# A change to a kernel

A Trainium2 kernel in Tile for eight cores. Each change is traced through the code before it is run; then its result is given, and at the end why.

## The inputs

From the reference program:

~~~python
kernel_name = 'mk_adj_preln_d2_adj_r2_8fb99b'
~~~

The reference program's inputs, by name, type and shape, before any split over the cores:

~~~text
x: bfloat16 [2048, 256]
adj: bfloat16 [2048, 2048]
L0_gnn_W_sa: bfloat16 [256, 256]
L0_gnn_a_sa: bfloat16 [1, 512]
L0_gnn_W_gcnb: bfloat16 [256, 256]
L0_gnn_b_gcnb: bfloat16 [256]
L0_gnn_Wa: bfloat16 [1, 512]
L0_gnn_ba: bfloat16 [1]
L0_gnn_Wb: bfloat16 [1, 512]
L0_gnn_bb: bfloat16 [1]
L1_gnn_weight: bfloat16 [256, 256]
L1_gnn_bias: bfloat16 [256]
L1_gnn_node_w: bfloat16 [256, 1]
L1_gnn_edge_w: bfloat16 [256, 256]
~~~

## The kernel

This version passes the check below.

~~~python
from concourse import mybir
from concourse.masks import make_identity
A = mybir.AluOpType
F = mybir.ActivationFunctionType
E = mybir.EngineType
f32 = mybir.dt.float32
bf = mybir.dt.bfloat16
X = mybir.AxisListType.X
NEG = -9000000000000000.0
def input_shard_spec():
    eight = ("core_a", "core_b", "hbm")
    return {"x": (eight, None), "adj": (eight, None)}
def kernel(tc, ins, outs):
    with tc.manual_schedule(engines={E.PE, E.DVE, E.Activation, E.Pool, E.SP}):
        emit(tc, ins, outs)
def emit(tc, ins, outs):
    nc = tc.nc
    out = outs[0]
    V, S, G, T = nc.vector, nc.scalar, nc.gpsimd, nc.tensor
    sp, ac = nc.sync, nc.scalar
    with tc.sbuf_pool(name="sb", bufs=1) as sb, tc.sbuf_pool(name="wk", bufs=2) as wk, tc.psum_pool(
        name="ps", bufs=1
    ) as ps:
        def bank(b, shape, dt, name):
            return ps.tile(list(shape), dt, name=name, offset=2048 * b)
        def late(dma, after):
            tc.add_manual_dep(
                dma.ins,
                after.ins.name,
                mybir.DependencyInfo(mybir.DependencyClass.Sync, mybir.DependencyReason.DATA),
                reason="keep the DMA engines free for the exchange",
            )
        sra = sb.tile([128, 8, 2], f32, name="sra")
        h0a = [sb.tile([128, 8, 256], bf, name=f"h0a{t}") for t in range(2)]
        hwa = [sb.tile([128, 8, 258], bf, name=f"hwa{t}") for t in range(2)]
        kTa = [sb.tile([128, 8, 256], bf, name=f"kTa{t}") for t in range(2)]
        supa = [sb.tile([128, 8, 129], f32, name=f"supa{t}") for t in range(2)]
        oa = [sb.tile([128, 8, 256], bf, name=f"oa{t}") for t in range(2)]
        xb = sb.tile([128, 2, 256], bf, name="xb")
        sp.dma_start(out=xb[:], in_=ins["x"][:, :].rearrange("(t p) d -> p t d", p=128))
        Wsa = sb.tile([128, 2, 256], bf, name="Wsa")
        sp.dma_start(out=Wsa[:], in_=ins["L0_gnn_W_sa"][:, :].rearrange("(k p) h -> p k h", p=128))
        rowA = sb.tile([4, 128], bf, name="rowA")
        sp.dma_start(out=rowA[:], in_=ins["L0_gnn_a_sa"][:, :].rearrange("o (r c) -> (o r) c", c=128))
        adj = sb.tile([128, 2, 2048], bf, name="adj")
        adjv = ins["adj"][:, :].rearrange("(t p) j -> p t j", p=128)
        for h in range(2):
            sp.dma_start(out=adj[:, :, h * 1024 : h * 1024 + 1024], in_=adjv[:, :, h * 1024 : h * 1024 + 1024])
        rowB = sb.tile([10, 128], bf, name="rowB")
        sp.dma_start(out=rowB[0:4, :], in_=ins["L0_gnn_Wa"][:, :].rearrange("o (r c) -> (o r) c", c=128))
        sp.dma_start(out=rowB[4:8, :], in_=ins["L0_gnn_Wb"][:, :].rearrange("o (r c) -> (o r) c", c=128))
        sp.dma_start(out=rowB[8:10, :], in_=ins["L1_gnn_node_w"][:, :].rearrange("(r c) o -> (r o) c", c=128))
        brow = sb.tile([128, 258], bf, name="brow")
        G.memset(brow[:], 0.0)
        row0 = sb.tile([128, 128], bf, name="row0")
        G.memset(row0[:], 0.0)
        G.memset(row0[0:1, :], 1.0)
        sp.dma_start(out=brow[0:1, 0:256], in_=ins["L0_gnn_b_gcnb"][:].unsqueeze(0))
        sp.dma_start(out=brow[0:1, 256:257], in_=ins["L0_gnn_ba"][:].unsqueeze(0))
        sp.dma_start(out=brow[0:1, 257:258], in_=ins["L0_gnn_bb"][:].unsqueeze(0))
        half = sb.tile([128, 2], f32, name="half")
        V.memset(half[:], -0.5)
        ones = sb.tile([128, 128], bf, name="ones")
        V.memset(ones[:], 1.0)
        onesf = sb.tile([128, 128], f32, name="onesf")
        V.memset(onesf[:], 1.0)
        tbl = sb.tile([128, 2], f32, name="tbl")
        S.activation(tbl[:], half[:], F.Exp)
        idn = sb.tile([128, 128], bf, name="idn")
        make_identity(nc, idn[:])
        cc_ctx = tc.collective(
            replica_groups=[list(range(8))],
            shared_outs=[t[:] for t in (sra, *h0a, *hwa, *kTa, *supa, *oa)],
            sems=11,
        )
        with cc_ctx as cc:
            def bcast(i, dst, src):
                inc = cc.remote_dma_broadcast_einops(dst, src, remote_sem=cc.sems[i], repeat="R p f -> S p R f")
                cc.wait_inc(cc.sems[i], inc, acquire=[dst])
                return cc.last_trigger
            def spin(dst, n):
                for _ in range(n):
                    T.matmul(dst, lhsT=ones[:], rhs=ones[:, 0:1].to_broadcast([128, 256]), start=True, stop=True)
            warm = bank(0, [128, 512], f32, "warm")
            spin(warm[:, 0:256], 11)
            st = sb.tile([128, 2, 6], f32, name="st")
            mv = sb.tile([128, 2, 2], f32, name="mv")
            ve = sb.tile([128, 2], f32, name="ve")
            r0 = sb.tile([128, 2], f32, name="r0")
            for t in range(2):
                V.bn_stats(st[:, t], xb[:, t])
            for t in range(2):
                V.bn_aggr(mv[:, t], st[:, t])
            V.tensor_scalar(ve[:], mv[:, :, 1], 1e-5, None, A.add)
            G.tensor_tensor(r0[:], ve[:], half[:], A.pow)
            hc = sb.tile([128, 2, 256], f32, name="hc")
            h0 = sb.tile([128, 2, 256], bf, name="h0")
            for t in range(2):
                V.tensor_scalar(hc[:, t], xb[:, t], mv[:, t, 0:1], 0.0, A.subtract, A.max)
            wtp = [bank(1 + 4 * hk, [128, 256], bf, f"wtp{hk}") for hk in range(2)]
            WsT = sb.tile([128, 2, 256], bf, name="WsT")
            for hk in range(2):
                for dk in range(2):
                    T.transpose(wtp[hk][:, dk * 128 : dk * 128 + 128], Wsa[:, dk, hk * 128 : hk * 128 + 128], idn[:])
                S.copy(WsT[:, hk], wtp[hk][:])
            ctp = bank(2, [128, 4], bf, "ctp")
            T.transpose(ctp[:], rowA[:], idn[0:4, 0:4])
            colA = sb.tile([128, 4], bf, name="colA")
            V.tensor_copy(colA[:], ctp[:])
            spin(warm[:, 0:256], 3)
            wrp = bank(3, [128, 256], f32, "wrp")
            for hk in range(2):
                T.matmul(
                    wrp[:],
                    lhsT=colA[:, 2 + hk : 3 + hk].to_broadcast([128, 128]),
                    rhs=WsT[:, hk],
                    start=hk == 0,
                    stop=hk == 1,
                )
            wlp = bank(6, [128, 2], f32, "wlp")
            for dk in range(2):
                for hk in range(2):
                    T.matmul(
                        wlp[:, dk : dk + 1],
                        lhsT=WsT[:, hk, dk * 128 : dk * 128 + 128],
                        rhs=colA[:, hk : hk + 1],
                        start=hk == 0,
                        stop=hk == 1,
                    )
            adjT = sb.tile([128, 16, 256], bf, name="adjT")
            adp = []
            def adj_tr(q):
                adp.append(bank((4, 1, 6, 7)[q], [128, 4, 256], bf, f"adp{q}"))
                for jj in range(4):
                    J = 2 * (4 * (q % 2) + jj) + q // 2
                    for t in range(2):
                        T.transpose(adp[q][:, jj, t * 128 : t * 128 + 128], adj[:, t, J * 128 : J * 128 + 128], idn[:])
            S.activation(h0[:, 0], hc[:, 0], F.Copy, scale=r0[:, 0:1])
            V.tensor_scalar(h0[:, 1], hc[:, 1], r0[:, 1:2], None, A.mult)
            raw = sb.tile([128, 2], f32, name="raw")
            srm = sb.tile([128, 2], f32, name="srm")
            whi = sb.tile([128, 2], bf, name="whi")
            wlo = sb.tile([128, 2], bf, name="wlo")
            for t in range(2):
                junk = wk.tile([128, 256], f32, name="junk")
                V.tensor_tensor_reduce(junk[:], hc[:, t], wrp[:], 1.0, 0.0, A.mult, A.add, raw[:, t : t + 1])
                if t == 0:
                    V.tensor_copy(whi[:], wlp[:])
            V.tensor_tensor(wlo[:], wlp[:], whi[:], A.subtract)
            V.tensor_tensor(srm[:], raw[:], r0[:], A.mult)
            bcast(0, sra[:], srm[:])
            for t in range(2):
                bcast(1 + t, h0a[t][:], h0[:, t])
            htp = bank(2, [128, 2, 256], bf, "htp")
            for t in (1, 0):
                for k in range(2):
                    T.transpose(htp[:, k, t * 128 : t * 128 + 128], h0[:, t, k * 128 : k * 128 + 128], idn[:])
            hT = sb.tile([128, 2, 256], bf, name="hT")
            S.copy(hT[:], htp[:])
            adj_tr(0)
            slp = bank(5, [128, 256], f32, "slp")
            n = 0
            for k in range(2):
                for w in (whi, wlo):
                    T.matmul(slp[:], lhsT=w[:, k : k + 1].to_broadcast([128, 128]), rhs=hT[:, k], start=n == 0, stop=n == 3)
                    n += 1
            bjo = sb.tile([128, 2], f32, name="bjo")
            S.activation(bjo[:], srm[:], F.Exp, scale=-0.01)
            slb = sb.tile([128, 256], f32, name="slb")
            S.copy(slb[:], slp[:])
            V.tensor_copy(adjT[:, 0:4], adp[0][:])
            hwp = bank(3, [128, 2, 256], f32, "hwp")
            for t in range(2):
                for k in range(2):
                    T.matmul(hwp[:, t], lhsT=hT[:, k, t * 128 : t * 128 + 128], rhs=Wsa[:, k], start=k == 0, stop=k == 1)
            adj_tr(1)
            ctb = bank(0, [128, 10], bf, "ctb")
            colB = sb.tile([128, 10], bf, name="colB")
            T.transpose(ctb[:], rowB[:], idn[0:10, 0:10])
            slc = bank(4, [128, 2], f32, "slc")
            for t in range(2):
                n = 0
                for k in range(2):
                    for w in (whi, wlo):
                        T.matmul(
                            slc[:, t : t + 1],
                            lhsT=hT[:, k, t * 128 : t * 128 + 128],
                            rhs=w[:, k : k + 1],
                            start=n == 0,
                            stop=n == 3,
                        )
                        n += 1
            adj_tr(2)
            adj_tr(3)
            hw = sb.tile([128, 2, 258], bf, name="hw")
            for c in range(2):
                G.tensor_copy(hw[:, :, 256 + c], bjo[:])
            for t in range(2):
                mark = S.activation(hw[:, t, 0:256], hwp[:, t], F.Copy, scale=bjo[:, t : t + 1])
            S.copy(colB[:], ctb[:])
            epb = sb.tile([128, 2], f32, name="epb")
            S.activation(epb[:], slc[:], F.Exp, scale=0.01)
            Wgx = sb.tile([128, 2, 258], bf, name="Wgx")
            late(sp.dma_start(out=Wgx[:, :, 0:256], in_=ins["L0_gnn_W_gcnb"][:, :].rearrange("(k p) h -> p k h", p=128)), mark)
            Ew = sb.tile([128, 2, 256], bf, name="Ew")
            sp.dma_start(out=Ew[:], in_=ins["L1_gnn_edge_w"][:, :].rearrange("(k p) h -> p k h", p=128))
            Wt = sb.tile([128, 2, 256], bf, name="Wt")
            sp.dma_start(out=Wt[:], in_=ins["L1_gnn_weight"][:, :].rearrange("(k p) h -> p k h", p=128))
            biasb = sb.tile([128, 256], bf, name="biasb")
            sp.dma_start(out=biasb[:], in_=ins["L1_gnn_bias"][:].partition_broadcast(128))
            ET = sb.tile([128, 16, 256], bf, name="ET")
            BIG = 1.0e9
            nms, zts = [], []
            def nm_g(g):
                nm = wk.tile([128, 4, 256], bf, name="nm")
                V.tensor_scalar(nm[:], adjT[:, g * 4 : g * 4 + 4], 0.0, BIG, A.is_equal, A.mult)
                nms.append(nm)
                zts.append(wk.tile([128, 4, 256], f32, name="zt", bufs=3))
            def sr_col(g, jj):
                return sra[:, 4 * (g % 2) + jj, g // 2 : g // 2 + 1]
            def z_g(g, lo, hi):
                for jj in range(lo, hi):
                    V.scalar_tensor_tensor(zts[g][:, jj], slb[:], sr_col(g, jj), nms[g][:, jj], A.add, A.max)
            zps = {}
            def z_pool_a(g, jj):
                zps[g] = wk.tile([128, 256], f32, name="zp")
                G.tensor_scalar(zps[g][:], slb[:], sr_col(g, jj), 0.0, A.add, A.max)
            def z_pool_b(g, jj):
                G.tensor_tensor(zts[g][:, jj], zps[g][:], nms[g][:, jj], A.add)
            def exp_g(g, lo=0, hi=4):
                S.activation(ET[:, g * 4 + lo : g * 4 + hi], zts[g][:, lo:hi], F.Exp, scale=-0.99)
            agg = [None, None]
            TT = sb.tile([128, 2, 256], bf, name="TT")
            def t_mm(ti, g):
                t = g // 2
                if g == 0:
                    agg[ti] = bank((0, 3)[ti], [128, 2, 128], f32, f"agg{ti}")
                for rr in range(4):
                    for k in range(2):
                        T.matmul(
                            agg[ti][:, k],
                            lhsT=h0a[t][:, 4 * (g % 2) + rr, k * 128 : k * 128 + 128],
                            rhs=adjT[:, g * 4 + rr, ti * 128 : ti * 128 + 128],
                            start=g == 0 and rr == 0 and k == 0,
                            stop=g == 3 and rr == 3 and k == 1,
                        )
            def t_ev(ti):
                S.copy(TT[:, :, ti * 128 : ti * 128 + 128], agg[ti][:])
            xbps = []
            def xb_bias(t):
                xbp = bank((2, 5)[t], [128, 258], f32, f"xbp{t}")
                xbps.append(xbp)
                T.matmul(xbp[:], lhsT=row0[:], rhs=brow[:], start=True, stop=False)
                for k in range(2):
                    T.matmul(
                        xbp[:, 256:258],
                        lhsT=hT[:, k, t * 128 : t * 128 + 128],
                        rhs=colB[:, 2 + k : 7 + k : 4],
                        start=False,
                        stop=False,
                    )
            xa = [None, None]
            def u_mm(ti, g):
                if g == 0:
                    xa[ti] = bank((1, 4)[ti], [128, 257], f32, f"xa{ti}")
                for rr in range(4):
                    T.matmul(
                        xa[ti][:],
                        lhsT=ET[:, g * 4 + rr, ti * 128 : ti * 128 + 128],
                        rhs=hwa[g // 2][:, 4 * (g % 2) + rr, 0:257],
                        start=g == 0 and rr == 0,
                        stop=g == 3 and rr == 3,
                    )
            def xb_mm(t):
                for k in range(2):
                    T.matmul(xbps[t][:], lhsT=TT[:, k, t * 128 : t * 128 + 128], rhs=Wgx[:, k], start=False, stop=k == 1)
            atts, xbss = [], []
            def att_t(t):
                att = sb.tile([128, 2], f32, name=f"att{t}")
                S.activation(att[:], xbps[t][:, 256:258], F.Tanh, scale=0.5)
                S.activation(att[:], att[:], F.Copy, scale=0.5, bias=0.5)
                atts.append(att)
                xbs = sb.tile([128, 256], f32, name=f"xbs{t}")
                S.activation(xbs[:], xbps[t][:, 0:256], F.Copy, scale=att[:, 1:2])
                xbss.append(xbs)
            nm_g(0)
            z_pool_a(1, 3)
            for t in range(2):
                bcast(3 + 7 * t, hwa[t][:], hw[:, t])
            z_g(0, 0, 1)
            V.tensor_copy(adjT[:, 4:8], adp[1][:])
            z_g(0, 1, 2)
            nm_g(1)
            z_g(0, 2, 4)
            xb_bias(0)
            xb_bias(1)
            t_mm(0, 0)
            t_mm(0, 1)
            z_pool_b(1, 3)
            z_pool_a(2, 3)
            S.copy(adjT[:, 8:12], adp[2][:])
            exp_g(0)
            S.copy(adjT[:, 12:16], adp[3][:])
            z_g(1, 0, 2)
            nm_g(2)
            z_g(1, 2, 3)
            t_mm(1, 0)
            t_mm(1, 1)
            z_pool_b(2, 3)
            z_pool_a(3, 3)
            exp_g(1)
            z_g(2, 0, 2)
            nm_g(3)
            z_g(2, 2, 3)
            t_mm(0, 2)
            t_mm(0, 3)
            z_pool_b(3, 3)
            t_ev(0)
            exp_g(2)
            z_g(3, 0, 3)
            u_mm(0, 0)
            u_mm(0, 1)
            exp_g(3, 0, 2)
            exp_g(3, 2, 4)
            V.tensor_scalar(epb[:], epb[:], 1e-5, None, A.mult)
            for k in range(2):
                V.tensor_copy(Wgx[:, k, 256:258], colB[:, k : 5 + k : 4])
            nmask = sb.tile([128, 2, 2048], bf, name="nmask")
            V.tensor_scalar(nmask[:, 0], adj[:, 0], 0.0, -NEG, A.is_le, A.mult)
            xh = sb.tile([128, 2, 256], f32, name="xh")
            V.tensor_scalar(xh[:], xb[:], 0.5, None, A.add)
            t_mm(1, 2)
            xb_mm(0)
            att_t(0)
            u_mm(0, 2)
            u_mm(0, 3)
            t_mm(1, 3)
            t_ev(1)
            etp = bank(6, [128, 2, 256], bf, "etp")
            for hk in range(2):
                for dk in range(2):
                    T.transpose(etp[:, hk, dk * 128 : dk * 128 + 128], Ew[:, dk, hk * 128 : hk * 128 + 128], idn[:])
            EwT = sb.tile([128, 2, 256], bf, name="EwT")
            u_mm(1, 0)
            u_mm(1, 1)
            xb_mm(1)
            S.copy(EwT[:], etp[:])
            u_mm(1, 2)
            u_mm(1, 3)
            M = sb.tile([128, 2, 256], bf, name="M")
            mps = bank(7, [128, 512], f32, "mps")
            def m_mm():
                for dk in range(2):
                    for hk in range(2):
                        T.matmul(
                            mps[:, dk * 256 : dk * 256 + 256],
                            lhsT=EwT[:, hk, dk * 128 : dk * 128 + 128],
                            rhs=EwT[:, hk],
                            start=hk == 0,
                            stop=hk == 1,
                        )
            x1 = sb.tile([128, 2, 256], f32, name="x1")
            x1b = sb.tile([128, 2, 256], f32, name="x1b")
            lgo = sb.tile([128, 2], f32, name="lgo")
            h1 = sb.tile([128, 2, 256], bf, name="h1")
            h1T = sb.tile([128, 2, 2, 128], bf, name="h1T")
            gT = sb.tile([128, 2, 2, 128], bf, name="gT")
            sup = [sb.tile([128, 129], f32, name=f"sup{t}") for t in range(2)]
            y = sb.tile([128, 2, 256], f32, name="y")
            th = sb.tile([128, 2, 256], f32, name="th")
            st1 = sb.tile([128, 2, 6], f32, name="st1")
            mv1 = sb.tile([128, 2, 2], f32, name="mv1")
            ve1 = sb.tile([128, 2], f32, name="ve1")
            r1 = sb.tile([128, 2], f32, name="r1")
            c1 = sb.tile([128, 2, 256], f32, name="c1")
            ca = sb.tile([128, 2], f32, name="ca")
            ra = sb.tile([128, 2], f32, name="ra")
            def tail_y(t):
                V.scalar_tensor_tensor(y[:, t], xa[t][:, 0:256], ca[:, t : t + 1], xbss[t][:], A.mult, A.add)
                S.activation(th[:, t], y[:, t], F.Tanh, scale=0.5)
            def tail_x(t):
                V.scalar_tensor_tensor(x1[:, t], th[:, t], 0.5, xh[:, t], A.mult, A.add)
            def tail_b(t):
                V.bn_stats(st1[:, t], x1[:, t])
            def tail_a(t):
                V.bn_aggr(mv1[:, t], st1[:, t])
            def tail_v(t):
                V.tensor_scalar(ve1[:, t : t + 1], mv1[:, t, 1:2], 1e-5, None, A.add)
                G.tensor_tensor(r1[:, t : t + 1], ve1[:, t : t + 1], half[:, 0:1], A.pow)
            def tail_m(t):
                V.tensor_scalar(c1[:, t], x1[:, t], mv1[:, t, 0:1], 0.0, A.subtract, A.max)
            def tail_h(t):
                V.tensor_scalar(h1[:, t], c1[:, t], r1[:, t : t + 1], None, A.mult)
                h1p = bank((0, 1)[t], [128, 2, 128], bf, f"h1p{t}")
                for k in range(2):
                    T.transpose(h1p[:, k], h1[:, t, k * 128 : k * 128 + 128], idn[:])
                return h1p
            def tail_t(t, h1p):
                (S.copy if t == 0 else V.tensor_copy)(h1T[:, t], h1p[:])
                bcast(4 + t, kTa[t][:], h1T[:, t].rearrange("p k i -> p (k i)"))
            def tail_c(t, i):
                if i == 0:
                    V.tensor_scalar(ra[:, t : t + 1], atts[t][:, 0:1], 1e-30, None, A.max)
                elif i == 1:
                    V.reciprocal(ra[:, t : t + 1], ra[:, t : t + 1])
                elif i == 2:
                    V.scalar_tensor_tensor(
                        ca[:, t : t + 1], xa[t][:, 256:257], epb[:, t : t + 1], ra[:, t : t + 1], A.add, A.mult
                    )
                else:
                    V.reciprocal(ca[:, t : t + 1], ca[:, t : t + 1])
            def tail_g(t):
                gp = bank(3, [128, 2, 128], f32, f"gp{t}")
                for dk in range(2):
                    for k in range(2):
                        T.matmul(gp[:, dk], lhsT=M[:, k, dk * 128 : dk * 128 + 128], rhs=h1T[:, t, k], start=k == 0, stop=k == 1)
                S.activation(gT[:, t], gp[:], F.Copy, scale=-1.0)
            def tail_s(t):
                sup_p = bank(6 + t, [128, 257], f32, f"supp{t}")
                for k in range(2):
                    T.matmul(sup_p[:, 0:256], lhsT=h1T[:, t, k], rhs=Wt[:, k], start=k == 0, stop=k == 1)
                for k in range(2):
                    T.matmul(sup_p[:, 256:257], lhsT=h1T[:, t, k], rhs=colB[:, 8 + k : 9 + k], start=k == 0, stop=k == 1)
                S.copy(sup[t][:, 0:128].bitcast(bf), sup_p[:, 0:256])
                S.copy(sup[t][:, 128:129], sup_p[:, 256:257])
                S.copy(lgo[:, t : t + 1], sup_p[:, 256:257])
            lgo = sb.tile([128, 2], f32, name="lgo")
            idle = bank(2, [128, 512], f32, "idle")
            m_mm()
            for i in range(4):
                tail_c(0, i)
            tail_y(0)
            att_t(1)
            V.tensor_scalar(nmask[:, 1], adj[:, 1], 0.0, -NEG, A.is_le, A.mult)
            tail_x(0)
            tail_b(0)
            S.copy(M[:], mps[:].rearrange("p (k d) -> p k d", k=2))
            tail_a(0)
            tail_v(0)
            tail_c(1, 0)
            tail_m(0)
            tail_c(1, 1)
            tail_c(1, 2)
            spin(idle[:, 0:256], 4)
            hp0 = tail_h(0)
            tail_c(1, 3)
            tail_t(0, hp0)
            tail_y(1)
            tail_x(1)
            tail_b(1)
            spin(idle[:, 0:256], 2)
            tail_a(1)
            tail_v(1)
            tail_m(1)
            tail_g(0)
            tail_s(0)
            bcast(6, supa[0][:], sup[0][:])
            spin(idle[:, 0:256], 6)
            mx = sb.tile([128, 2, 2], f32, name="mx")
            sm = sb.tile([128, 2, 2], f32, name="sm")
            sm2 = sb.tile([128, 1], f32, name="sm2")
            na = sb.tile([128, 2], f32, name="na")
            eps, ems, Ps, pts, PTs = {}, {}, {}, {}, {}
            o_ps = {}
            def l1_e(t, c, part=range(4)):
                if part[0] == 0:
                    eps[t, c] = bank((4, 0)[t], [128, 2, 512], f32, f"ep{t}{c}")
                for i in part:
                    q, k = divmod(i, 2)
                    T.matmul(
                        eps[t, c][:, q],
                        lhsT=gT[:, t, k],
                        rhs=kTa[c][:, q * 4 : q * 4 + 4, k * 128 : k * 128 + 128],
                        start=k == 0,
                        stop=k == 1,
                    )
            def l1_max(t, c):
                em = wk.tile([128, 1024], f32, name="em", bufs=4)
                mk = nmask[:, t].rearrange("p (r u i) -> p r u i", u=2, i=128)[:, :, c]
                V.tensor_tensor_reduce(
                    em[:].rearrange("p (r i) -> p r i", i=128),
                    eps[t, c][:].rearrange("p q (r i) -> p (q r) i", i=128),
                    mk,
                    1.0,
                    3.0e38,
                    A.add,
                    A.min,
                    mx[:, t, c : c + 1],
                )
                ems[t, c] = em
            def l1_exp(t, c, i=0, pieces=1):
                if i == 0:
                    Ps[t, c] = wk.tile([128, 1024], bf, name="P", bufs=4)
                w = 1024 // pieces
                S.activation(
                    Ps[t, c][:, i * w : i * w + w],
                    ems[t, c][:, i * w : i * w + w],
                    F.Exp,
                    scale=-1.0,
                    bias=mx[:, t, c : c + 1],
                    accum_out=sm2[:] if i else sm[:, t, c : c + 1],
                )
            def l1_tr(t, c, lo=0, hi=8):
                if lo == 0:
                    pts[t, c] = bank(2 + t, [128, 8, 128], bf, f"pt{t}{c}")
                for r in range(lo, hi):
                    T.transpose(pts[t, c][:, r], Ps[t, c][:, r * 128 : r * 128 + 128], idn[:])
            def l1_pt(t, c):
                PT = wk.tile([128, 8, 128], bf, name="PT", bufs=4)
                V.tensor_tensor(PT[:], pts[t, c][:], adjT[:, c * 8 : c * 8 + 8, t * 128 : t * 128 + 128], A.mult)
                PTs[t, c] = [PT[:, r] for r in range(8)]
            def l1_last(t, c):
                PTs[t, c] = []
                for h in range(2):
                    pt = bank((3, 4)[h], [128, 4, 128], bf, f"ptl{h}")
                    for r in range(4):
                        T.transpose(pt[:, r], Ps[t, c][:, h * 512 + r * 128 : h * 512 + r * 128 + 128], idn[:])
                    PT = sb.tile([128, 4, 128], bf, name=f"PTl{h}")
                    V.tensor_tensor(PT[:], pt[:], adjT[:, c * 8 + h * 4 : c * 8 + h * 4 + 4, t * 128 : t * 128 + 128], A.mult)
                    PTs[t, c] += [PT[:, r] for r in range(4)]
                    yield
            def l1_av(t, c, lo=0, hi=8):
                if lo == 0:
                    o_ps[t, c] = bank({(0, 0): 6, (1, 0): 7, (0, 1): 5, (1, 1): 1}[t, c], [128, 256], f32, f"ops{t}{c}")
                sv = supa[c][:, :, 0:128].bitcast(bf)
                for r in range(lo, hi):
                    T.matmul(o_ps[t, c][:], lhsT=PTs[t, c][r], rhs=sv[:, r], start=r == 0, stop=r == 7)
            lg = sb.tile([128, 2, 8], f32, name="lg")
            lm = sb.tile([128, 1], f32, name="lm")
            gm = sb.tile([1, 1], f32, name="gm")
            ngm = sb.tile([128, 1], f32, name="ngm")
            le = sb.tile([128, 16], f32, name="le")
            ls = sb.tile([128, 1], f32, name="ls")
            oe = sb.tile([128, 2], f32, name="oe")
            lr = sb.tile([128, 1], f32, name="lr")
            idf = sb.tile([128, 128], f32, name="idf")
            G.tensor_copy(idf[:], idn[:])
            mm = sb.tile([128, 2], f32, name="mm")
            dm = sb.tile([128, 2, 2], f32, name="dm")
            wm = sb.tile([128, 2, 2], f32, name="wm")
            wsu = sb.tile([128, 2, 2], f32, name="wsu")
            den = sb.tile([128, 2], f32, name="den")
            rdn = sb.tile([128, 2], f32, name="rdn")
            wf = sb.tile([128, 2, 2], f32, name="wf")
            accs = {}
            def l1_acc(t):
                w = wf[:, t]
                accs[t] = wk.tile([128, 256], f32, name="acc")
                V.scalar_tensor_tensor(accs[t][:], o_ps[t, 0][:], w[:, 0:1], x1b[:, t], A.mult, A.add)
            def l1_out(t):
                w = wf[:, t]
                ob = wk.tile([128, 256], bf, name="ob")
                V.scalar_tensor_tensor(ob[:], o_ps[t, 1][:], w[:, 1:2], accs[t][:], A.mult, A.add)
                ov = out[:, :].rearrange("(r u p) d -> p r u d", r=8, u=2)
                bcast(8 + t, oa[t][:], ob[:])
                sp.dma_start(out=ov[:, :, t], in_=oa[t][:])
            l1_e(0, 0, range(1))
            hp1 = tail_h(1)
            tail_t(1, hp1)
            l1_e(0, 0, range(1, 3))
            tail_g(1)
            l1_e(0, 0, range(3, 4))
            tail_s(1)
            bcast(7, supa[1][:], sup[1][:])
            for t in range(2):
                G.tensor_tensor(x1b[:, t], x1[:, t], biasb[:], A.add)
            l1_max(0, 0)
            l1_exp(0, 0)
            l1_e(1, 0)
            l1_max(1, 0)
            l1_exp(1, 0)
            l1_e(0, 1)
            l1_max(0, 1)
            l1_exp(0, 1)
            def mm_t(t):
                V.tensor_tensor(mm[:, t : t + 1], mx[:, t, 0:1], mx[:, t, 1:2], A.min)
                G.tensor_tensor(dm[:, t], mx[:, t], mm[:, t : t + 1].to_broadcast([128, 2]), A.subtract)
                S.activation(wm[:, t], dm[:, t], F.Exp, scale=-1.0)
            def den_t(t):
                G.tensor_tensor(wsu[:, t], wm[:, t], sm[:, t], A.mult)
                G.tensor_tensor(den[:, t : t + 1], wsu[:, t, 0:1], wsu[:, t, 1:2], A.add)
            def wf_t(t):
                V.tensor_scalar(wf[:, t], wm[:, t], oe[:, t : t + 1], rdn[:, t : t + 1], A.mult, A.mult)
            for t in range(2):
                G.tensor_copy(lg[:, t], supa[t][:, :, 128])
            mm_t(0)
            den_t(0)
            V.reduce_max(lm[:], lg[:].rearrange("p t r -> p (t r)"), X)
            l1_tr(0, 0)
            l1_e(1, 1)
            lmp = bank(4, [1, 128], f32, "lmp")
            T.transpose(lmp[:], lm[:], idf[:])
            l1_pt(0, 0)
            V.tensor_reduce(gm[:], lmp[:], X, A.max, negate=True)
            l1_tr(1, 0)
            gmp = bank(5, [128, 1], f32, "gmp")
            T.matmul(gmp[:], lhsT=onesf[0:1, :], rhs=gm[:], start=True, stop=True)
            S.copy(ngm[:], gmp[:])
            S.activation(le[:], lg[:].rearrange("p t r -> p (t r)"), F.Exp, bias=ngm[:], accum_out=ls[:])
            S.activation(oe[:], lgo[:], F.Exp, bias=ngm[:])
            l1_max(1, 1)
            l1_exp(1, 1, 0, 2)
            l1_exp(1, 1, 1, 2)
            l1_tr(0, 1)
            lsp = bank(5, [128, 1], f32, "lsp")
            T.matmul(lsp[:], lhsT=onesf[:], rhs=ls[:], start=True, stop=True)
            l1_av(0, 0)
            l1_pt(0, 1)
            V.reciprocal(rdn[:, 0:1], den[:, 0:1])
            V.reciprocal(lr[:], lsp[:])
            V.tensor_scalar(oe[:], oe[:], lr[:], None, A.mult)
            wf_t(0)
            l1_pt(1, 0)
            mm_t(1)
            l1_acc(0)
            l1_av(0, 1)
            last = l1_last(1, 1)
            next(last)
            next(last)
            l1_av(1, 0)
            G.tensor_tensor(sm[:, 1, 1:2], sm[:, 1, 1:2], sm2[:], A.add)
            den_t(1)
            l1_out(0)
            l1_av(1, 1)
            V.reciprocal(rdn[:, 1:2], den[:, 1:2])
            wf_t(1)
            l1_acc(1)
            l1_out(1)
~~~

## The check

Each version is built for the chip and then run in the instruction-level simulator with its race detector on. The run must end, and the outputs must be finite and agree with the reference within bounds. A version can fail by a data race, a semaphore race, a deadlock, NaN or inf, wrong values, a read of memory that it has not written, or a refusal by the build. The simulator fills memory that was never written with NaN and refuses most reads of bytes that still belong to an earlier tile. Tile gives a tile its slot at its first write; tiles of one tag take their slots in the order in which the code first writes them, while other ready work may be reordered; a deadlock over slots is found when the kernel is built.

## Change 1, to the kernel above

~~~diff
--- before.py
+++ after.py
@@ -1,5 +1,7 @@
 from concourse import mybir
+from concourse.libnrt import PhysicalAddress, logical_to_physical_core_id
 from concourse.masks import make_identity
+from concourse.replica_groups import get_dma_mask_from_physical
 A = mybir.AluOpType
 F = mybir.ActivationFunctionType
 E = mybir.EngineType
@@ -78,6 +80,24 @@
                 inc = cc.remote_dma_broadcast_einops(dst, src, remote_sem=cc.sems[i], repeat="R p f -> S p R f")
                 cc.wait_inc(cc.sems[i], inc, acquire=[dst])
                 return cc.last_trigger
+            def gather(i, dst, src):
+                for arm in tc.SwitchCoreId([E.Pool], n=256):
+                    rank = arm.logical % 8
+                    cores = [
+                        logical_to_physical_core_id(arm.logical - rank + r, arm.node_id_4, trn_type="TRN2") for r in range(8)
+                    ]
+                    masks = [get_dma_mask_from_physical(c, cores[0]) for c in cores]
+                    to = PhysicalAddress.from_phys(cores[0], node_id=arm.node_id_4)
+                    cc.remote_dma(
+                        dst[:, rank],
+                        src,
+                        remote_sem=cc.sems[i],
+                        pid=to.pnc,
+                        routing_id=to.rid,
+                        dma_engine_mask=masks[rank],
+                    )
+                    if rank == 0:
+                        cc.wait_inc(cc.sems[i], sum(m.bit_count() for m in masks), acquire=[dst])
             def spin(dst, n):
                 for _ in range(n):
                     T.matmul(dst, lhsT=ones[:], rhs=ones[:, 0:1].to_broadcast([128, 256]), start=True, stop=True)
@@ -552,7 +572,7 @@
                 ob = wk.tile([128, 256], bf, name="ob")
                 V.scalar_tensor_tensor(ob[:], o_ps[t, 1][:], w[:, 1:2], accs[t][:], A.mult, A.add)
                 ov = out[:, :].rearrange("(r u p) d -> p r u d", r=8, u=2)
-                bcast(8 + t, oa[t][:], ob[:])
+                gather(8 + t, oa[t][:], ob[:])
                 sp.dma_start(out=ov[:, :, t], in_=oa[t][:])
             l1_e(0, 0, range(1))
             hp1 = tail_h(1)
~~~

### Trace

1. Hunks in order.
- Imports: `PhysicalAddress`, `logical_to_physical_core_id`, `get_dma_mask_from_physical`. No buffer or semaphore is touched.
- New helper `gather(i, dst, src)`: a Pool switch over 256 core ids, one `cc.remote_dma` per arm into `dst[:, rank]` at the core `cores[0]`, on `cc.sems[i]`. It adds one `cc.wait_inc` only where `rank == 0`.
- `l1_out`: `bcast(8 + t, oa[t][:], ob[:])` becomes `gather(8 + t, oa[t][:], ob[:])`. It touches `oa0`, `oa1`, the `ob` slots (pool `wk`, 2 bufs) and semaphores 8 and 9. The line `sp.dma_start(out=ov[:, :, t], in_=oa[t][:])` is unchanged. No PSUM bank or tag size changes.

2. Arm selection: `rank = arm.logical % 8`. For logical 0, rank is 0 and the list runs over logical 0..7. For logical 3, rank is 3, `arm.logical - rank + r` gives 0..7, and `cores[0]` is logical 0. For logical 7 the list is the same. For logical 255, rank is 7 and the list is 248..255. The group in use is `list(range(8))`, so the arms that run are 0..7, and all of them address core 0.

3. Shapes: `oa[t]` is [128, 8, 256] bf16, so `dst[:, rank]` is [128, 256]. `ob` is [128, 256] bf16. Sizes and dtypes agree, and no cast is asked of the DMA. Each rank has its own 512-byte column range per partition, rank r at bytes 512r to 512r+511, so the eight senders never overlap. The old einops `R p f -> S p R f` also put the sender index in the middle dimension, so the layout that `ov` expects, with `r` indexing that dimension, is preserved on the receiver.

4. Semaphore count: does the wait on core 0 match what arrives? Sender r uses `dma_engine_mask=masks[rank]` with `masks[r] = get_dma_mask_from_physical(cores[r], cores[0])`. Receiver 0 waits for `sum(m.bit_count() for m in masks)` over the same eight masks. One increment per masked engine makes the sum the full count, with rank 0's own copy included. The Trainium skill says each participating engine's increment is a strongly ordered write landing after that engine's data, so the full sum means that all eight blocks have landed. How this builder scales a remote increment is not printed, but both sides come from one formula. Semaphores 8 and 9 serve one gather each: `bcast(3 + 7 * t, ...)` uses 3 and 10, and the others use 0, 1, 2, 4, 5, 6, 7. All eleven indices, 0..10, are distinct. No two transfers' increments can fill the same wait.

5. Could Pool deadlock? On core 0 the send precedes the wait in the arm. Work on Pool before `l1_out(0)` includes `den_t(1)` and the add into `sm[:, 1, 1:2]`. After it comes only the second gather. The other seven cores need nothing from core 0's Pool after its wait at semaphore 8, because every input exchange (0..7 and 10) is triggered earlier. Each sender reaches its `gather(8)`, so core 0's wait is met. The second gather runs the same way. No cycle shows here.

6. Source lifetime: `ob` has two slots in `wk` and is written twice, once per t. No third `ob` reuses a slot, so a late read by a remote DMA meets no overwrite. `V.scalar_tensor_tensor(ob[:], ...)` writes the whole tile before the send on the traced dependency.

7. Who writes `oa[t]` before `sp.dma_start(out=ov[:, :, t], in_=oa[t][:])`? On core 0, eight remote writes land in columns 0..7 and `cc.wait_inc(..., acquire=[dst])` gates the reader, so that read closes.

8. Is the same true on core 3? Its arm issues `cc.remote_dma(dst[:, rank], src, ..., pid=to.pnc, routing_id=to.rid)`, where `to` is `cores[0]`. The bytes land in `oa[t][:, 3]` of core 0, not of core 3. No other sender addresses core 3, as step 2 shows every arm names `cores[0]`. A search for another writer of `oa` finds the tile creation, the `shared_outs` list, and this helper: no memset and no local copy. The removed `bcast` was the only code that filled `oa` on cores 1..7, with its wait. So `oa0` and `oa1` on those cores are never written.

9. Does core 3 skip the output DMA? The `sp.dma_start` line is outside `gather` and outside any arm, so every core runs it. On core 3 it copies all 128 × 8 × 256 elements of `oa[t]` to `ov[:, :, t]`, and both t values together cover the whole output. The check fills unwritten memory with NaN, so these are NaN bytes, and cores 1..7 put NaN in their entire `out`. A declared write that the builder may record for `dst[:, rank]` orders instructions but puts no data into the local SBUF.

10. Does anything excuse cores 1..7? `input_shard_spec` names only `x` and `adj`; no printed line says that the output is taken from core 0 alone. The earlier version delivered the full output to all eight cores. If only core 0's output were compared and the NaN copies went unexamined, the change would be harmless, since steps 3 to 5 close core 0. That remains the one open way to pass.

11. Remaining places: the `l1_out(0)` and `l1_out(1)` calls are the only users of `gather`. Earlier exchanges keep `bcast`. The Pool arms issue no PSUM access, so the rule that GpSimd cannot reach PSUM is not involved.

12. Weighing: core 0's path holds in shape, count and order. The fault is certain on every schedule for seven of eight cores: the output DMA reads `oa[t]`, which nothing on those cores or sent to them has filled. With NaN fill, it is met as NaN in their outputs; calling it an unwritten read is the close alternative. A check of core 0's output alone would let it pass. The forecast is NaN in an output.

Verdict before the run: it produces NaN or inf (chance of passing: 36 in 100).

### Result

The version read memory that it had not written, or went out of bounds.

~~~text
concourse.bass_interp.WorkerFailure: Worker process crashed during simulation: 2 (exit code 1), 3 (exit code 1), 4 (exit code 1), 5 (exit code 1), 6 (exit code 1), 7 (exit code 1), 8 (exit code 1)
Worker 2 raised RuntimeError: Attempt to read data for sbuf tensor oa0_114 (id: 15) accessed memory that's uninitialized
(The other workers' errors are in this exception's `raised`, and on stderr.)
~~~

## Trying a fix

Steps 8 and 9 found it: the change leaves `oa` unfilled on cores 1..7, yet `sp.dma_start` runs everywhere. Worker 2 names `oa0`, its first such read; the seven crashed workers, 2 to 8, are likely cores 1 to 7. The store belongs in the arm of the gather's receiver.

~~~diff
--- before.py
+++ after.py
@@ -81,6 +81,6 @@
                 cc.wait_inc(cc.sems[i], inc, acquire=[dst])
                 return cc.last_trigger
-            def gather(i, dst, src):
-                for arm in tc.SwitchCoreId([E.Pool], n=256):
+            def gather(i, dst, src, land):
+                for arm in tc.SwitchCoreId([E.Pool, E.SP], n=256):
                     rank = arm.logical % 8
                     cores = [
@@ -99,4 +99,5 @@
                     if rank == 0:
                         cc.wait_inc(cc.sems[i], sum(m.bit_count() for m in masks), acquire=[dst])
+                        sp.dma_start(out=land, in_=dst)
             def spin(dst, n):
                 for _ in range(n):
@@ -573,6 +574,5 @@
                 V.scalar_tensor_tensor(ob[:], o_ps[t, 1][:], w[:, 1:2], accs[t][:], A.mult, A.add)
                 ov = out[:, :].rearrange("(r u p) d -> p r u d", r=8, u=2)
-                gather(8 + t, oa[t][:], ob[:])
-                sp.dma_start(out=ov[:, :, t], in_=oa[t][:])
+                gather(8 + t, oa[t][:], ob[:], ov[:, :, t])
             l1_e(0, 0, range(1))
             hp1 = tail_h(1)
~~~

Only the arm with `rank == 0` now reads `oa0` and `oa1`, and its read waits for the count announced in that arm. Cores 1 to 7 send and store nothing, so the unwritten read is gone. The risks are the second engine in the switch and a comparison of `out` on cores 1 to 7, which the kernel no longer writes. Gathering to one core suggests that its output is the one compared, so a pass is the likelier end. Chance of passing: 66 in 100.

The patched version passed the check.

The pass confirms that the store may sit in the receiver's arm, and that the check asks no `out` of cores 1 to 7. "Cores 1 to 7 send and store nothing" is half wrong: they still send their blocks to core 0. The patch cures the fault; a separate switch on `E.SP` after the gather is another place, not run. The patched version was not run on a chip.

## Why change 1 failed

The rule comes from the check's terms: a DMA store's read of an SBUF tile never written is refused, whether or not its result is compared. Before the change, the `bcast` filled `oa[t]` on every core, so the store could stand outside any arm. A default `cc.wait_inc` executes nothing, and the join pads the other arms' counts, so no wait held the store back on the cores without data. A chip would likely run to the end and store stale SBUF bytes on seven cores, core 0 unharmed (not run).

The trace in hindsight. The forecast named the wrong failure: NaN in an output, where the simulator refused the read first. The cause is right: steps 2, 8 and 9 decided it, and step 12 set the true outcome aside as "the close alternative".

Step 9, "cores 1..7 put NaN in their entire `out`": the read was refused, so it put nothing in `out`. Step 10, "the change would be harmless", and step 12, "A check of core 0's output alone would let it pass": the refusal falls on the read, before any comparison. Step 5, "core 0's Pool after its wait at semaphore 8": the default `cc.wait_inc` puts no wait on Pool; its conclusion of no cycle stands.

Step 10's doubt is settled: the patched version, in which cores 1 to 7 store no output, passes. Step 4 rested on an unprinted increment scale, and the pass is consistent with its conclusion. No second fault showed.

To carry over. When an all-core broadcast becomes a gather to one core, check every unconditional reader of the destination on the other cores: a padded wait lets the read proceed, but writes no bytes, and where nothing else has written the destination the simulator refuses a DMA's read of it even if that output is not compared.
